# A change to a kernel

A Trainium2 kernel in raw Bass. Each change is traced through the code before it is run; then its result is given, and at the end why.

## The inputs

From the reference program:

~~~python
kernel_name = 'mk_adj_resnorm_d2_adj_r2_0a8c50'
~~~

The reference program's inputs, by name, type and shape:

~~~text
x: float32 [8, 1024, 512]
adj: float32 [8, 1024, 1024]
L0_gnn_mean_relation: float32 [4]
L0_gnn_precision_relation: float32 [4]
L0_gnn_W: float32 [4, 128, 512]
L1_gnn_router_w: float32 [512, 4]
L1_gnn_router_b: float32 [4]
L1_gnn_expert_w: float32 [4, 512, 512]
L1_gnn_bn_gamma: float32 [4, 512]
L1_gnn_bn_beta: float32 [4, 512]
~~~

## The kernel

This version passes the check below. Parts that the changes do not touch are left out, as marked.

~~~python
from contextlib import ExitStack
import concourse.bass as bass
from concourse import mybir
ALU = mybir.AluOpType
ACT = mybir.ActivationFunctionType
F32 = mybir.dt.float32
F16 = mybir.dt.float16
I32 = mybir.dt.int32
AX_X = mybir.AxisListType.X
P = 128
LN_EPS = 1e-5
BN_EPS = 1e-5
# ... lines 13 to 15 left out
ADJ_SCALE = 2.0 ** 10
X1_SCALE = 2.0 ** 8
OUT_EPS = LN_EPS * X1_SCALE ** 2
Z_SCALE = 2.0
W_SCALE = 2.0 ** 8
SOLO = 2
OTHERS = (0, 1, 3)
COLUMN = {0: 0, 1: 1, 3: 2, 2: 3}
ADJ_RING = 3
X_RING = 10
RING = 6
Z_LAG = 10
O_LAG = 14
def wait(eng, sem, value):
    if value > 0:
        eng.wait_ge(sem, value)
def gnn_program(nc, x, adj, mean_rel, prec_rel, w0, router_w, router_b, expert_w, gamma, beta, x1_spill,
                out_spill, w_planes, out):
    NB, NR, D = x.shape
    NK = mean_rel.shape[0]
    E = expert_w.shape[0]
    T = NR // P
    C = D // P
    G = 4
    HALF = NR // 2
    TILES = NB * T
    KW = D // NK
    LAST = TILES + O_LAG + 2
    KEPT = TILES - O_LAG - 1
    assert T == 8 and C == 4 and NK == 4 and HALF == 512 and KW == P and E == 4
    with ExitStack() as ctx:
        def sb(name, shape, dt=F32):
            return ctx.enter_context(nc.sbuf_tensor(name, shape, dt))
        def sem(name):
            return ctx.enter_context(nc.semaphore(name))
        def sems(name, n):
            return [sem(f"{name}{i}") for i in range(n)]
        adj_in = sb("adj_in", [P, ADJ_RING, NR])
# ... lines 54 to 57 left out
        w0T = sb("w0T", [P, 2, C, D], F16)
        x_turn = sb("x_turn", [P, 2, 2, 2, C, P], F16)
        adj_cut = sb("adj_cut", [P, 2, 2, NR], F16)
        wgt = sb("wgt", [P, 2, NK - 1, NR])
        zT = sb("zT", [P, 2, 2, C, HALF], F16)
        o_stage = sb("o_stage", [P, 2, HALF])
        ident = sb("ident", [P, P])
        ones = sb("ones", [1, P])
        ones_h = sb("ones_h", [P, 2], F16)
# ... lines 67 to 73 stand in the diff
        rest = sb("rest", [P, 1])
        y_stat = sb("y_stat", [P, 2, 6])
        y_mv = sb("y_mv", [P, 2, 2, 2])
        neg_mean = sb("neg_mean", [P, 2, 2])
        rstd = sb("rstd", [P, 2, 2])
        o_stat = sb("o_stat", [P, 2, C, 2, 6])
        o_mv = sb("o_mv", [P, NB, C, 2])
# ... lines 81 to 88 left out
        sc_int = sb("sc_int", [1, 2], I32)
        hot_row = sb("hot_row", [1, NB, E])
        hot = sb("hot", [P, NB, E])
        hot_part = sb("hot_part", [P, NB, E])
        gamT = sb("gamT", [P, E, C])
        betT = sb("betT", [P, E, C])
        e_sum = sb("e_sum", [P, E, 2 * C])
# ... lines 96 to 106 stand in the diff
        ps_o = ctx.enter_context(nc.psum_tensor("ps_o", [P, 512], F32))
        ps_s = ctx.enter_context(nc.psum_tensor("ps_s", [P, 512], F32))
        tot = ps_t[:].rearrange("p a n -> p (a n)")
# ... lines 110 to 112 left out
        x1_stored, o_stored = sems("x1_stored", X_RING // 2), sems("o_stored", 2)
        w_landed, w0_landed = sem("w_landed"), sem("w0_landed")
        experts_landed, planes_stored = sems("experts_landed", E), sem("planes_stored")
# ... lines 116 to 130 stand in the diff
        pool_half, pool_var, pool_rstd = sem("pool_half"), sem("pool_var"), sem("pool_rstd")
        pool_as, pool_ah, pool_al = (sem(f"pool_{k}") for k in ("as", "ah", "al"))
        pool_xs, pool_xh, pool_xl = (sem(f"pool_{k}") for k in ("xs", "xh", "xl"))
        pool_neg, pool_x1, pool_1h, pool_1l = (sem(f"pool_{k}") for k in ("neg", "x1", "1h", "1l"))
        o_back, x1_back, y_stored = (sems(name, RING) for name in ("o_back", "x1_back", "y_stored"))
        xT, x_cut = x_turn[:, 0], x_turn[:, 1]
        def flat(tensor, names):
            return tensor.rearrange(f"p {names} -> p ({names})")
        PART = T * D // 2
        wgt_flat = flat(wgt[:], "a k n")
        adjT_flat = flat(adjT[:], "a h t n").bitcast(F32)
        x1p_flat = flat(x1p[:], "a h t n").bitcast(F32)
        zT_flat = flat(zT[:], "a h c n").bitcast(F32)
        def part(whole, i, at=0):
            return whole[:, at + i * PART:at + (i + 1) * PART]
# ... lines 146 to 152 stand in the diff
                   [part(wgt_flat, 0), flat(adj_cut[:], "a h n").bitcast(F32)],
                   [flat(x_turn[:], "s a h c n").bitcast(F32), flat(w0T[:], "a c n").bitcast(F32)],
                   parts(adjT_flat, 2),
                   parts(adjT_flat, 4),
                   [part(x1p_flat, 3), flat(w_sel[:], "a c n").bitcast(F32)]]
        y_areas = [None,
                   parts(adjT_flat, 0),
                   parts(x1p_flat, 0),
                   [part(flat(adj_in[:], "a n"), 0), part(x1p_flat, 2)],
                   parts(adjT_flat, 6),
# ... lines 163 to 169 stand in the diff
        def y_row(i, t):
            return y_buf[i][t // G][:, t % G, :]
        early_in = flat(adjT[:, 1], "h t n").bitcast(F32).rearrange("p (e n) -> p e n", e=E)
        late_in = flat(w_sel[:], "a c n").bitcast(F32)
        plane_buf = [flat(x1p[:, 1], "h t n").rearrange("p (e a n) -> p e a n", e=2, a=2),
                     flat(zT[:], "a h c n").rearrange("p (e a n) -> p e a n", e=2, a=2)]
# ... lines 176 to 186 left out
        def landed(sems_, n):
            return sems_[n % RING], n // RING * 32 + (32 if n % RING else 0)
        END_ROWS = NB * T - G
        def even_rows(j):
            return (j + 1) // 2 if j <= END_ROWS else END_ROWS // 2 + j - END_ROWS
        def is_even(j):
            return j % 2 == 0 or j >= END_ROWS
        def second_bank(u):
            return u > KEPT and u % 2 == 1
        def ps_out(u):
            return ps_t[:, 0, :] if second_bank(u) else ps_o[:]
        def out_unit(u):
            half, k = u % T // G, u % G
# ... lines 200 to 206 stand in the diff
            adj_tiles = adj.rearrange("b (t p) n -> (b t) p n", p=P)
            x_tiles = x.rearrange("b (t p) n -> (b t) p n", p=P)
            x1_pairs = x1_spill.rearrange("b (g t p) n -> (b g) p t n", t=2, p=P)
            def load_adj(m):
                wait(sp, act_solo, m - ADJ_RING + 1)
                sp.dma_start(adj_in[:, m % ADJ_RING, :], adj_tiles[m]).then_inc(adj_landed[m % ADJ_RING], 16)
# ... lines 213 to 218 left out
            def turn_adj(m):
# ... lines 220 to 222 left out
                if t == 0:
                    wait(sp, pe_z, (b - 2) * T + G)
                if t == G:
                    wait(sp, pe_z, (b - 2) * T + T)
                sp.wait_ge(pool_al, m + 1)
                sp.dma_start_transpose(adjT[:, b % 2, :, :, t * P:(t + 1) * P].rearrange("p h t n -> p (h t) n"),
                                       flat(adj_cut[:, m % 2], "h n")).then_inc(adj_turned[m % 2], 16)
            def turn_x(m):
                wait(sp, pe_h, m - 1)
                sp.wait_ge(pool_xl, m + 1)
                sp.dma_start_transpose(xT[:, m % 2].rearrange("p h c n -> p (h c) n"),
                                       flat(x_cut[:, m % 2], "h c n")).then_inc(x_turned[m % 2], 16)
# ... lines 235 to 240 stand in the diff
            load_adj(1)
            load_x(1)
            load_x(2)
# ... lines 244 to 249 left out
            for n in range(LAST):
                b, u = n // T, n - O_LAG
                if n % 2 == 0 and 0 <= n - 4 < TILES - T:
                    pair = (n - 4) // 2
                    sp.wait_ge(pool_x1, 2 * pair + 2)
                    at = 2 * pair % X_RING
# ... lines 256 to 270 left out
                if 0 <= u - 1 < KEPT:
                    half, k = (u - 1) % T // G, (u - 1) % G
                    sp.wait_ge(act_o, u)
                    dst = out_spill.rearrange("b (c p) n -> b c p n", p=P)[(u - 1) // T, k, :, half * HALF:(half + 1) * HALF]
# ... lines 275 to 288 left out
            def fetch_o(n):
                i, b = n % RING, batch_of(n)
                if n == 1:
                    sp.wait_ge(o_stored[0], KEPT // 2 * 16 + 16)
                    sp.wait_ge(dve_ws, NK * (TILES - 1))
                    for half in (slice(0, HALF // 2), slice(HALF // 2, HALF)):
                        sp.dma_start(o_chunk(i, 0)[:, half], out_spill[b, 0:P, half]).then_inc(o_back[i], 16)
                elif 1 < n < NB:
                    if n == 2:
                        sp.wait_ge(pe_h, TILES)
                    elif n == 3:
                        sp.wait_ge(pe_z, TILES - T)
                    elif n == 4:
                        sp.wait_ge(pe_z, TILES)
                    elif n == 5:
                        sp.wait_ge(pe_o, TILES)
                    else:
                        sp.wait_ge(pe_back, (n - RING + 1) * T)
                        wait(sp, *landed(o_back, n - RING))
                    for k in range(2):
                        sp.wait_ge(o_stored[k], (b + 1) * T * 8)
                    for h in range(2):
                        src = out_spill.rearrange("b (h c p) n -> b h p c n", h=2, p=P)[b, h]
# ... lines 312 to 327 stand in the diff
                    sp.wait_ge(act_solo, TILES)
                elif n in (1, 2):
                    sp.wait_ge(pe_z, TILES - T)
                for pair in range(b * G, (b + 1) * G):
                    sp.wait_ge(x1_stored[pair % 5], 16 * (pair // 5 + 1))
                for g in range(2):
# ... lines 334 to 346 stand in the diff
        def _(pool):
            g = nc.gpsimd
            def cut_adj(m):
                tile, cut = adj_in[:, m % ADJ_RING, :], adj_cut[:, m % 2]
                pool.wait_ge(adj_landed[m % ADJ_RING], 16 * (m // ADJ_RING + 1))
                g.tensor_scalar(tile, tile, ADJ_SCALE, 1.0, ALU.mult, ALU.mult).then_inc(pool_as, 1)
                pool.wait_ge(pool_as, m + 1)
                wait(pool, adj_turned[m % 2], 16 * (m // 2))
                g.tensor_scalar(cut[:, 0, :], tile, 1.0, 1.0, ALU.mult, ALU.mult).then_inc(pool_ah, 1)
                pool.wait_ge(pool_ah, m + 1)
                g.tensor_tensor(cut[:, 1, :], tile, cut[:, 0, :], ALU.subtract).then_inc(pool_al, 1)
# ... lines 358 to 366 left out
            def norm_pair(p):
# ... lines 368 to 376 left out
                for m in (2 * p, 2 * p + 1):
                    b, t = m // T, m % T
                    row = x_in[:, m % X_RING, :]
# ... lines 380 to 382 left out
                    if t == 0:
                        wait(pool, pe_z, (b - 1) * T)
                        if b == 1:
                            pool.wait_ge(planes_stored, 16 * E)
                    g.tensor_scalar(x1p[:, b % 2, 0, t, :], row, 1.0, 1.0, ALU.mult, ALU.mult).then_inc(pool_1h, 1)
                    pool.wait_ge(pool_1h, m + 1)
                    g.tensor_tensor(x1p[:, b % 2, 1, t, :], row, x1p[:, b % 2, 0, t, :], ALU.subtract).then_inc(pool_1l, 1)
            g.memset(minus_half[:], -0.5).then_inc(pool_half, 1)
            g.memset(ident[:], 0.0).then_inc(pool_const, 1)
            pool.wait_ge(pool_const, 1)
# ... lines 393 to 398 stand in the diff
            for n in range(TILES + 4):
                if n + 1 < TILES:
                    cut_adj(n + 1)
                if n + 2 < TILES:
# ... lines 403 to 469 stand in the diff
            def weigh_others(n):
                act.wait_ge(act_sq, NK * n + NK - 1)
                w = flat(wgt[:, n % 2], "k n")
                s.activation(w, w, ACT.Exp, scale=-1.0).then_inc(act_w, 1)
            def weigh_solo(n):
                act.wait_ge(act_sq, NK * n + NK)
                wait(act, dve_ws, NK * n - 1)
                s.activation(tot, adj_in[:, n % ADJ_RING, :], ACT.Exp, scale=-1.0).then_inc(act_solo, 1)
            def sum_reciprocal(m):
                act.wait_ge(dve_tot, 3 * m + 3)
                s.activation(tot, tot, ACT.Ln, scale=SUM_SCALE).then_inc(act_ln, 1)
                act.wait_ge(act_ln, m + 1)
                s.activation(tot, tot, ACT.Exp, scale=-1.0).then_inc(act_rec, 1)
            for n in range(LAST):
                if n < TILES:
                    act.wait_ge(pool_as, n + 1)
# ... lines 486 to 492 stand in the diff
                    act.wait_ge(experts_landed[e], 16)
                    s.activation(planes(e)[:, 0, part_], expert_in(e)[:, part_], ACT.Copy, scale=W_SCALE).then_inc(act_whi, 1)
                u = n - Z_LAG - 1
                if 0 <= u < TILES:
                    half, k = u % T // G, u % G
                    act.wait_ge(pe_z, u + 1)
                    if k == 0:
                        wait(act, pe_o, u - G)
                    if u == 0:
                        act.wait_ge(planes_stored, 16 * E)
                    s.activation(zT[:, 0, half, k, :], ps_z[:, u % 2, :], ACT.Copy,
                                 scale=Z_SCALE / (ADJ_SCALE * X1_SCALE)).then_inc(act_z, 1)
                u = n - O_LAG - 1
                if 0 <= u < TILES:
                    k = u % G
                    act.wait_ge(pe_o, u + 1)
                    if u >= KEPT:
                        act.wait_ge(dve_ws, NK * (TILES if u // T == NB - 1 else TILES - 1))
                        for j in range(2):
                            act.wait_ge(adj_turned[j], 16 * TILES // 2)
# ... lines 513 to 524 stand in the diff
                    for c in range(C):
                        act.wait_ge(pe_w0, c + 1)
                        s.activation(w0T[:, 0, c, :], w0_banks[c], ACT.Copy, scale=W0_SCALE).then_inc(act_w0, 1)
# ... lines 528 to 558 stand in the diff
                if n < NB:
                    relu(n, (0, 1))
                if 0 <= n - 2:
                    odd_squares(n - 2, 1)
                if n < NB:
# ... lines 564 to 595 stand in the diff
                    v.scalar_tensor_tensor(out=w0T[:, 1, c, :], in0=w0_banks[c], scalar=W0_SCALE, in1=w0T[:, 0, c, :],
                                           op0=ALU.mult, op1=ALU.subtract).then_inc(dve_w0, 1)
                dve.wait_ge(router_landed, 32)
# ... lines 599 to 602 left out
            done = [0]
            def then(ins):
                done[0] += 1
                ins.then_inc(dve_bn, 1)
                dve.wait_ge(dve_bn, done[0])
            def expert_shares():
                dve.wait_ge(pe_hot, 1)
                then(v.tensor_copy(hot[:], ps_s[:, 64:64 + NB * E].rearrange("p (b e) -> p b e", b=NB)))
                then(v.tensor_reduce(e_cnt[:], hot[:].rearrange("p b e -> p e b"), AX_X, ALU.add))
                then(v.tensor_scalar(e_cnt[:], e_cnt[:], 1.0 / NR, None, ALU.max))
                then(v.reciprocal(e_cnt[:], e_cnt[:]))
                for b in range(NB):
                    last = v.tensor_tensor(hot_part[:, b, :], hot[:, b, :], e_cnt[:], ALU.mult)
                then(last)
# ... lines 617 to 622 stand in the diff
                b = n // T - 1
                if k == 0:
                    dve.wait_ge(pe_score, b + 1)
                    step = v.scalar_tensor_tensor(out=sc, in0=ps_s[0:1, 8:8 + E], scalar=1.0 / (NR * X1_SCALE),
                                                  in1=rb[:], op0=ALU.mult, op1=ALU.add)
                else:
                    dve.wait_ge(dve_routing, 4 * b + k)
                if k == 1:
                    step = v.reduce_max(sc_max[:], sc, AX_X)
# ... lines 632 to 642 left out
            def low_z(u):
                dve.wait_ge(act_z, u + 1)
                half, k = u % T // G, u % G
                v.scalar_tensor_tensor(out=zT[:, 1, half, k, :], in0=ps_z[:, u % 2, :],
                                       scalar=Z_SCALE / (ADJ_SCALE * X1_SCALE), in1=zT[:, 0, half, k, :],
                                       op0=ALU.mult, op1=ALU.subtract).then_inc(dve_z, 1)
            def y_stats(m):
                dve.wait_ge(dve_y, m + 1)
                v.bn_stats(y_stat[:, m % 2, :], x_in[:, m % X_RING, :]).then_inc(dve_stat, 1)
            def y_mean_var(m):
                dve.wait_ge(dve_stat, m + 1)
                wait(dve, pool_x1, m // 2 * 2 - 2)
                v.memset(pad, 0.0)
# ... lines 656 to 663 stand in the diff
                    for c in range(C):
                        last = v.bn_aggr(o_mv[:, b, c, :], o_stat[:, b % 2, c, :, :].rearrange("p h s -> p (h s)"))
                    last.then_inc(dve_omv, 1)
            def row_sums(m):
                dve.wait_ge(act_rec, m + 1)
                for j in range(NK - 1):
                    v.scalar_tensor_tensor(out=wgt[:, m % 2, j, :], in0=wgt[:, m % 2, j, :],
                                           scalar=SUM_SCALE / W0_SCALE, in1=tot, op0=ALU.mult, op1=ALU.mult,
                                           accum_out=wsum[:, m % 2, j:j + 1]).then_inc(dve_ws, 1)
                    route(m + 1, j)
                dve.wait_ge(dve_ws, NK * m + NK - 1)
# ... lines 675 to 679 left out
            def weighted(m):
# ... lines 681 to 683 left out
                row = x_in[:, m % X_RING, :]
                for k in range(NK):
                    f = slice(k * KW, (k + 1) * KW)
                    last = v.scalar_tensor_tensor(out=row[:, f], in0=ps_h[:, m % 2, f],
# ... lines 688 to 698 left out
            for n in range(LAST):
# ... lines 700 to 712 left out
                if n % T == 3 and 0 < n // T <= NB:
# ... lines 714 to 717 left out
                    v.tensor_tensor(sumT[:], sumT[:], ps_s[:, C:2 * C], ALU.add).then_inc(dve_sumT, 1)
# ... lines 719 to 721 left out
                else:
                    for k in range(5):
                        route(n, k)
                if n < TILES:
                    sums(n)
                if n == 0:
# ... lines 728 to 771 stand in the diff
                if j == NB * T - 1:
                    dve.wait_ge(dve_mv2, d)
                v.memset(pad, 0.0)
                v.bn_aggr(r_mv[:, j // T % 4, j % T, :], y_stat[:, d % 2, :]).then_inc(dve_mv2, 1)
            dve.wait_ge(pool_1l, TILES)
            dve.wait_ge(dve_mv, TILES)
            for j in range(NB * T + 2):
                if j < NB * T:
# ... lines 780 to 786 stand in the diff
                    if is_even(j):
                        v.tensor_tensor(row, ps_y[t % 4], row, ALU.add).then_inc(dve_y2, 1)
                    else:
                        v.scalar_tensor_tensor(out=row, in0=ps_y[t % 4], scalar=1.0, in1=row, op0=ALU.mult, op1=ALU.add,
                                               accum_out=r_mv[:, n % 4, t, 0:1]).then_inc(dve_y2, 1)
                if 0 <= j - 1 < NB * T and is_even(j - 1):
# ... lines 793 to 798 stand in the diff
            PRODUCTS = ((0, 0), (0, 1), (1, 0))
            pe.wait_ge(pool_const, 2)
            pe.wait_ge(w0_landed, 16)
            for c in range(C):
                for n in range(NK):
                    last = te.transpose(w0_banks[c][:, n * P:(n + 1) * P], w0_in[:, n, c * P:(c + 1) * P], ident[:])
                last.then_inc(pe_w0, 1)
            pe.wait_ge(dve_w0, C + 2)
            def mean(b, half):
                for c in range(C):
                    for t in range(half * G, (half + 1) * G):
                        for side in range(2):
                            at = half * C + c
                            last = te.matmul(ps_s[:, at:at + 1], x1p[:, b % 2, side, t, c * P:(c + 1) * P], ones_h[:, 0:1],
                                             start=(t % G + side == 0), stop=(t % G == G - 1 and side == 1))
                return last
            def h_product(n):
                pe.wait_ge(x_turned[n % 2], 16 * (n // 2 + 1))
                wait(pe, dve_y, n - 1)
                for c in range(C):
                    for i, (left, right) in enumerate(PRODUCTS):
                        last = te.matmul(ps_h[:, n % 2, :], xT[:, n % 2, left, c, :], w0T[:, right, c, :],
                                         start=(c + i == 0), stop=(c == C - 1 and i == 2))
                last.then_inc(pe_h, 1)
            def z_product(u):
                b, half, k = u // T, u % T // G, u % G
# ... lines 825 to 830 left out
                for t in range(T):
                    for i, (left, right) in enumerate(PRODUCTS):
                        last = te.matmul(ps_z[:, u % 2, :], x1p[:, b % 2, left, t, k * P:(k + 1) * P],
# ... lines 834 to 836 left out
            def o_product(u):
                half, k = u % T // G, u % G
# ... lines 839 to 845 left out
                for c in range(C):
                    for i, (left, right) in enumerate(PRODUCTS):
                        last = te.matmul(ps_out(u), w_sel[:, left, c, k * P:(k + 1) * P], zT[:, right, half, c, :],
                                         start=(c + i == 0), stop=(c == C - 1 and i == 2))
                last.then_inc(pe_o, 1)
            for n in range(LAST):
                if n % T == 4 and 0 < n // T <= NB:
                    b = n // T - 1
                    pe.wait_ge(dve_sumT, 2 * b + 2)
                    for c in range(C):
                        last = te.matmul(ps_s[0:1, 8:8 + E], sumT[:, c:c + 1], rw[:, c, :],
# ... lines 857 to 868 left out
                if n % T == 6 and 0 <= n - 6 < TILES:
                    b = n // T
                    pe.wait_ge(pool_1l, b * T + G)
                    wait(pe, dve_route, b)
                    mean(b, 0)
# ... lines 874 to 882 stand in the diff
                                            ident[:])
                    last.then_inc(pe_back, 1)
_INS = ['x', 'adj', 'L0_gnn_mean_relation', 'L0_gnn_precision_relation', 'L0_gnn_W', 'L1_gnn_router_w',
        'L1_gnn_router_b', 'L1_gnn_expert_w', 'L1_gnn_bn_gamma', 'L1_gnn_bn_beta']
def kernel(**inputs):
# ... lines 888 to 897 left out
    nb, rows, width = inputs['x'].shape
    x1_spill = nc.dram_tensor("x1_spill", (nb, rows, width), F32, kind="Internal").ap()
    out_spill = nc.dram_tensor("out_spill", (nb, width, rows), F32, kind="Internal").ap()
# ... lines 901 to 906 left out
~~~

## The check

Each version is built for the chip and then run in the instruction-level simulator with its race detector on. The run must end, and the outputs must be finite and agree with the reference within bounds. A version can fail by a data race, a semaphore race, a deadlock, NaN or inf, wrong values, a read of memory that it has not written, or a refusal by the build. The simulator fills memory that was never written with NaN and refuses most reads of bytes that still belong to an earlier tile.

## Change 1, to the kernel above

~~~diff
--- before.py
+++ after.py
@@ -67,7 +67,7 @@
         neg_mu = sb("neg_mu", [P, NK])
         two_var = sb("two_var", [P, NK])
         root = sb("root", [P, NK])
-        root_sq = sb("root_sq", [P, NK])
+        spread_of = sb("spread_of", [P, NK])
         eps = sb("eps", [P, 3])
         minus_half = sb("minus_half", [P, T])
         wsum = sb("wsum", [P, 2, NK])
@@ -96,11 +96,10 @@
         e_cnt = sb("e_cnt", [P, E])
         e_sq = sb("e_sq", [P, E, C])
         e_lnv = sb("e_lnv", [P, E, C])
-        e_scale = sb("e_scale", [P, E, C])
-        e_bias = sb("e_bias", [P, E, C])
-        b_scale = sb("b_scale", [P, NB, C])
-        b_bias = sb("b_bias", [P, NB, C])
-        eps_bn, pad = (eps[:, k:k + 1] for k in range(2))
+        e_part = sb("e_part", [P, E, 2 * C])
+        e_sb = sb("e_sb", [P, E, 2 * C])
+        b_sb = sb("b_sb", [P, NB, 2 * C])
+        eps_bn, eps_out, pad = (eps[:, k:k + 1] for k in range(3))
         ps_t = ctx.enter_context(nc.psum_tensor("ps_t", [P, 2, 512], F32))
         ps_z = ctx.enter_context(nc.psum_tensor("ps_z", [P, 2, 512], F32))
         ps_h = ctx.enter_context(nc.psum_tensor("ps_h", [P, 2, 512], F32))
@@ -116,15 +115,17 @@
         gauss_landed, router_landed, bn_landed = sem("gauss_landed"), sem("router_landed"), sem("bn_landed")
         pe_h, pe_z, pe_o = (sem(f"pe_{k}") for k in ("h", "z", "o"))
         pe_mean, pe_score, pe_w0, pe_hot, pe_back = (sem(f"pe_{k}") for k in ("mean", "score", "w0", "hot", "back"))
-        act_root, act_sq, act_w, act_solo = (sem(f"act_{k}") for k in ("root", "sq", "w", "solo"))
+        act_sq, act_w, act_solo = (sem(f"act_{k}") for k in ("sq", "w", "solo"))
         act_ln, act_rec, act_z, act_o = (sem(f"act_{k}") for k in ("ln", "rec", "z", "o"))
         act_w0 = sem("act_w0")
         act_bn, act_relu, act_ssq, act_out = (sem(f"act_{k}") for k in ("bn", "relu", "ssq", "out"))
-        pool_odd, pool_even, pool_std, pool_out = (sem(f"pool_{k}") for k in ("odd", "even", "std", "out"))
+        pool_small, pool_std, pool_out = (sem(f"pool_{k}") for k in ("small", "std", "out"))
+        act_last, dve_out = sem("act_last"), sem("dve_out")
         dve_tot, dve_ws, dve_rest, dve_y, dve_stat, dve_mv = (
             sem(f"dve_{k}") for k in ("tot", "ws", "rest", "y", "stat", "mv"))
         dve_z, dve_ostat, dve_omv, dve_sumT = (sem(f"dve_{k}") for k in ("z", "ostat", "omv", "sumT"))
-        dve_routing, dve_route, dve_alpha, dve_const = (sem(f"dve_{k}") for k in ("routing", "route", "alpha", "const"))
+        dve_routing, dve_route = sem("dve_routing"), sem("dve_route")
+        pool_alpha, pool_gauss = sem("pool_alpha"), sem("pool_gauss")
         dve_w0, dve_wlo, dve_bn = sem("dve_w0"), sem("dve_wlo"), sem("dve_bn")
         dve_y2, dve_stat2, dve_mv2 = (sem(f"dve_{k}") for k in ("y2", "stat2", "mv2"))
         act_whi, pool_const, pool_nmr = sem("act_whi"), sem("pool_const"), sem("pool_nmr")
@@ -146,7 +147,7 @@
         def parts(whole, i):
             return [part(whole, i), part(whole, i + 1)]
         r_mv = adj_in[:, 2, 0:8 * T].rearrange("p (i t s) -> p i t s", i=4, s=2)
-        r_neg, r_std, r_nmr = (adj_in[:, 2, k * 4 * T:(k + 1) * 4 * T].rearrange("p (i t) -> p i t", i=4) for k in (2, 3, 4))
+        r_std, r_nmr = (adj_in[:, 2, k * 4 * T:(k + 1) * 4 * T].rearrange("p (i t) -> p i t", i=4) for k in (2, 3))
         FIRST_KEPT = (TILES - T) % X_RING
         assert FIRST_KEPT + G == X_RING
         o_areas = [parts(wgt_flat, 1),
@@ -163,7 +164,7 @@
                    parts(zT_flat, 0)]
         o_buf = [[h.rearrange("p (c n) -> p c n", c=C // 2) for h in o] for o in o_areas]
         y_buf = [[x_in[:, FIRST_KEPT:X_RING, :], x_in[:, 0:G, :]]] + [
-            [h.rearrange("p (t n) -> p t n", t=G) for h in y] for y in y_areas[1:]]
+            [h.rearrange("p (t n) -> p t n", t=G) for h in y] for y in y_areas[1:] + o_areas[2:4]]
         bn_a = o_stage[:, 1, 0:2 * NB * C * E]
         def o_chunk(i, k):
             return o_buf[i][k // 2][:, k % 2, :]
@@ -200,7 +201,7 @@
             if u >= KEPT:
                 return o_chunk(0 if u // T == NB - 1 else 1, k)[:, half * HALF:(half + 1) * HALF]
             return o_stage[:, k % 2, :]
-        BN_VAR, BN_DONE = 12, 19
+        BN_VAR, BN_DONE, BN_ALL = 16, 21, 23
         block = ctx.enter_context(nc.Block())
         @block.sync
         def _(sp):
@@ -235,6 +236,7 @@
             def load_expert(e):
                 sp.dma_start(expert_in(e).rearrange("p (c k) -> p c k", c=C),
                              expert_w.rearrange("e (c p) k -> e p c k", p=P)[e]).then_inc(experts_landed[e], 16)
+            sp.dma_start(two_var[:], prec_rel.rearrange("(o k) -> o k", o=1).broadcast_to([P, NK])).then_inc(gauss_landed, 16)
             load_adj(0)
             load_x(0)
             sp.dma_start(w0_in, w0.rearrange("n o d -> o n d")).then_inc(w0_landed, 16)
@@ -312,16 +314,18 @@
                         sp.dma_start(o_buf[i][h], src).then_inc(o_back[i], 16)
             def store_y(n):
                 for g in range(2):
-                    sp.wait_ge(pool_out, min(n * T + (g + 1) * G, (NB - 2) * T + G + (n == NB - 1) * (G + g * 2)))
-                    if n >= NB - 2 and g == 1:
-                        sp.wait_ge(act_out, G if n == NB - 2 else G + 2)
+                    if n < NB - 2 or g == 0:
+                        sp.wait_ge(pool_out, n * T + (g + 1) * G - (G if n == NB - 1 else 0))
+                    elif n == NB - 2:
+                        sp.wait_ge(act_out, G)
+                    else:
+                        sp.wait_ge(dve_out, G)
                     dst = out.rearrange("b (g t p) n -> b g p t n", g=2, p=P)[batch_of(n), g]
-                    sp.dma_start(dst, y_buf[n % RING][g]).then_inc(y_stored[n % RING], 16)
+                    sp.dma_start(dst, y_buf[n][g]).then_inc(y_stored[n % RING], 16)
             def fetch_x1(n):
                 i, b = n % RING, batch_of(n)
                 if n >= RING:
-                    sp.wait_ge(y_stored[i], 32)
-                    wait(sp, *landed(x1_back, n - RING))
+                    sp.wait_ge(pe_back, (n - RING + 3) * T)
                 elif n == 5:
                     sp.wait_ge(pe_o, TILES)
                 elif n == 3:
@@ -334,13 +338,20 @@
                     if n == 3 and g == 1:
                         sp.wait_ge(pe_z, TILES)
                     src = x1_spill.rearrange("b (g t p) n -> b g p t n", g=2, p=P)[b, g]
-                    sp.dma_start(y_buf[i][g], src).then_inc(x1_back[i], 16)
-            for n in range(NB + RING):
+                    sp.dma_start(y_buf[n][g], src).then_inc(x1_back[i], 16)
+            for n in range(RING):
                 fetch_o(n)
-                if 0 <= n - RING < NB:
-                    store_y(n - RING)
-                if 0 < n < NB:
+                if n > 0:
                     fetch_x1(n)
+            fetch_o(6)
+            store_y(0)
+            fetch_o(7)
+            store_y(1)
+            fetch_x1(6)
+            store_y(2)
+            fetch_x1(7)
+            for n in range(3, NB):
+                store_y(n)
             for i in range(RING):
                 sp.wait_ge(y_stored[i], len(range(i, NB, RING)) * 32)
         @block.gpsimd
@@ -393,6 +404,17 @@
             g.affine_select(out=ident[:], in_=ident[:], compare_op=ALU.not_equal, fill=1.0, base=0,
                             pattern=[[-1, P]], channel_multiplier=1).then_inc(pool_const, 1)
             g.iota(iota_i[:], pattern=[[1, E]], base=0, channel_multiplier=0).then_inc(pool_const, 1)
+            pool.wait_ge(gauss_landed, 32)
+            pool.wait_ge(pool_half, 1)
+            g.tensor_tensor(two_var[:], two_var[:], two_var[:], ALU.mult).then_inc(pool_alpha, 1)
+            pool.wait_ge(pool_alpha, 1)
+            g.tensor_scalar(two_var[:], two_var[:], 1e-14, 2.0, ALU.add, ALU.mult).then_inc(pool_alpha, 1)
+            pool.wait_ge(pool_alpha, 2)
+            g.tensor_tensor(root[:], two_var[:], minus_half[:, 0:NK], ALU.pow).then_inc(pool_alpha, 1)
+            g.tensor_scalar(neg_mu[:], neg_mu[:], -1.0, 1.0, ALU.mult, ALU.mult).then_inc(pool_alpha, 1)
+            pool.wait_ge(pool_alpha, 4)
+            g.tensor_scalar(spread_of[:], root[:], 1.0 / ADJ_SCALE, 1.0, ALU.mult, ALU.mult).then_inc(pool_gauss, 1)
+            g.tensor_tensor(neg_mu[:], neg_mu[:], root[:], ALU.mult).then_inc(pool_gauss, 1)
             cut_adj(0)
             cut_x(0)
             cut_x(1)
@@ -403,67 +425,50 @@
                     cut_x(n + 2)
                 if n % 2 == 1 and 0 <= n - 3 < TILES:
                     norm_pair((n - 3) // 2)
-            def odd_means(n, h):
-                rows = slice(h * G + 1, h * G + G, 2)
-                pool.wait_ge(dve_y2, n * T + h * G + G)
-                g.tensor_scalar(r_neg[:, n % 4, rows], r_mv[:, n % 4, rows, 0], -1.0 / D, 1.0,
-                                ALU.mult, ALU.mult).then_inc(pool_odd, 1)
             smalls = [0, 0]
             def inverse_std(n, first, last):
                 at, even, odd = n % 4, slice(first, last, 2), slice(first + 1, last, 2)
-                if n * T + first == END_ROWS:
-                    even, odd = slice(first, last), None
                 pool.wait_ge(dve_mv2, even_rows(n * T + last))
-                g.tensor_scalar(r_neg[:, at, even], r_mv[:, at, even, 0], -1.0, 1.0, ALU.mult, ALU.mult).then_inc(pool_even, 1)
-                g.tensor_scalar(r_std[:, at, even], r_mv[:, at, even, 1], 1.0, OUT_EPS, ALU.mult, ALU.add).then_inc(pool_even, 1)
-                smalls[0] += 2
-                if odd:
-                    pool.wait_ge(act_ssq, n * T + last - even_rows(n * T + last))
-                    g.tensor_scalar(r_std[:, at, odd], r_mv[:, at, odd, 1], 1.0 / D, OUT_EPS, ALU.mult, ALU.add).then_inc(pool_even, 1)
-                    smalls[0] += 1
-                pool.wait_ge(pool_even, smalls[0])
+                g.tensor_scalar(r_std[:, at, even], r_mv[:, at, even, 1], 1.0, OUT_EPS, ALU.mult, ALU.add).then_inc(pool_small, 1)
+                pool.wait_ge(act_ssq, n * G + last // 2)
+                g.tensor_scalar(r_std[:, at, odd], r_mv[:, at, odd, 1], float(D) ** -3, OUT_EPS, ALU.mult, ALU.add).then_inc(pool_small, 1)
+                g.tensor_scalar(r_mv[:, at, odd, 0], r_mv[:, at, odd, 0], 1.0 / D, 1.0, ALU.mult, ALU.mult).then_inc(pool_small, 1)
+                smalls[0] += 3
+                pool.wait_ge(pool_small, smalls[0])
                 g.tensor_tensor(r_std[:, at, first:last], r_std[:, at, first:last], minus_half[:, 0:last - first],
                                 ALU.pow).then_inc(pool_std, 1)
                 smalls[1] += 1
                 pool.wait_ge(pool_std, smalls[1])
             def minus_mean_over_std(n, first, last):
-                rows = slice(first, last)
-                g.tensor_tensor(r_nmr[:, n % 4, rows], r_neg[:, n % 4, rows], r_std[:, n % 4, rows], ALU.mult).then_inc(pool_nmr, 1)
+                at, rows = n % 4, slice(first, last)
+                g.tensor_tensor(r_nmr[:, at, rows], r_mv[:, at, rows, 0], r_std[:, at, rows], ALU.mult).then_inc(pool_nmr, 1)
+                pool.wait_ge(pool_nmr, 1)
+                g.tensor_scalar(r_nmr[:, at, rows], r_nmr[:, at, rows], -1.0, 1.0, ALU.mult, ALU.mult).then_inc(pool_nmr, 1)
             def norm_rows(n, rows):
                 for t in rows:
-                    row = y_row(n % RING, t)
-                    g.tensor_scalar(row, row, r_neg[:, n % 4, t:t + 1], r_std[:, n % 4, t:t + 1],
-                                    ALU.add, ALU.mult).then_inc(pool_out, 1)
+                    row = y_row(n, t)
+                    g.tensor_scalar(row, row, r_mv[:, n % 4, t, 0:1], r_std[:, n % 4, t:t + 1],
+                                    ALU.subtract, ALU.mult).then_inc(pool_out, 1)
             for n in range(NB):
-                odd_means(n, 0)
-                if n > 0:
-                    inverse_std(n - 1, 0, T)
-                    if n == NB - 1:
-                        minus_mean_over_std(n - 1, G, T)
-                    norm_rows(n - 1, range(0, G))
-                if n < NB - 1:
-                    odd_means(n, 1)
+                if n in (0, NB - 1):
+                    inverse_std(n, 0, G)
+                    norm_rows(n, range(0, G))
+                if n == 0:
+                    inverse_std(n, G, T)
+                    norm_rows(n, range(G, T))
                 if 0 < n < NB - 1:
-                    norm_rows(n - 1, range(G, T))
-            inverse_std(NB - 1, 0, G)
-            norm_rows(NB - 1, range(0, G))
-            inverse_std(NB - 1, G, T)
-            minus_mean_over_std(NB - 1, T - 2, T)
-            norm_rows(NB - 1, range(G, T - 2))
+                    inverse_std(n, 0, T)
+                    if n == NB - 2:
+                        minus_mean_over_std(n, G, T)
+                    norm_rows(n, range(0, G if n == NB - 2 else T))
         @block.scalar
         def _(act):
             s = nc.scalar
-            act.dma_start(two_var[:], prec_rel.rearrange("(o k) -> o k", o=1).broadcast_to([P, NK])).then_inc(gauss_landed, 16)
             act.dma_start(neg_mu[:], mean_rel.rearrange("(o k) -> o k", o=1).broadcast_to([P, NK])).then_inc(gauss_landed, 16)
             s.preload_act_table_set("natural_log_exp_and_others")
-            act.wait_ge(dve_alpha, 2)
-            s.activation(root_sq[:], two_var[:], ACT.Ln).then_inc(act_root, 1)
-            act.wait_ge(act_root, 1)
-            s.activation(root[:], root_sq[:], ACT.Exp, scale=-0.5).then_inc(act_root, 1)
-            act.wait_ge(dve_const, 3)
             spread = [act.alloc_register(f"spread{k}") for k in range(NK)]
-            for k in range(NK):
-                act.reg_load(spread[k], root_sq[0:1, k:k + 1].bitcast(I32))
+            def load_spread(k):
+                act.reg_load(spread[k], spread_of[0:1, k:k + 1].bitcast(I32))
             def square(n, k, to):
                 s.activation(to, adj_in[:, n % ADJ_RING, :], ACT.Square, bias=neg_mu[:, k:k + 1],
                              scale=spread[k]).then_inc(act_sq, 1)
@@ -486,7 +491,11 @@
                     wait(act, dve_ws, NK * (n - 1))
                     if n == 1:
                         act.wait_ge(pe_w0, C)
+                    if n == 0:
+                        act.wait_ge(pool_gauss, 2)
                     for j, k in enumerate(OTHERS):
+                        if n == 0:
+                            load_spread(k)
                         square(n, k, wgt[:, n % 2, j, :])
                 if 1 <= n <= 2 * E:
                     e, part_ = expert_half(n - 1)
@@ -513,12 +522,16 @@
                     else:
                         wait(act, o_stored[k % 2], u // 2 * 16)
                         wait(act, dve_ostat, u - 1)
-                    s.activation(out_unit(u), ps_out(u), ACT.Copy, scale=1.0 / (Z_SCALE * W_SCALE)).then_inc(act_o, 1)
+                    if u == TILES - 1:
+                        act.wait_ge(dve_ostat, TILES)
+                    s.activation(out_unit(u), ps_out(u), ACT.Copy).then_inc(act_o, 1)
                 if 0 <= n - 1 < TILES:
                     sum_reciprocal(n - 1)
                 if n < TILES:
                     weigh_others(n)
                     act.wait_ge(pool_al, n + 1)
+                    if n == 0:
+                        load_spread(SOLO)
                     square(n, SOLO, adj_in[:, n % ADJ_RING, :])
                     weigh_solo(n)
                 if n == 0:
@@ -528,31 +541,33 @@
             act.wait_ge(dve_bn, BN_VAR)
             s.activation(e_lnv[:], e_sq[:], ACT.Ln, bias=eps_bn).then_inc(act_bn, 1)
             act.wait_ge(act_bn, 1)
-            s.activation(e_scale[:], e_lnv[:], ACT.Exp, scale=-0.5).then_inc(act_bn, 1)
+            s.activation(e_sb[:, :, 0:C], e_lnv[:], ACT.Exp, scale=-0.5).then_inc(act_bn, 1)
             act.wait_ge(dve_bn, BN_DONE)
             def relu(n, chunks):
                 i, b = n % RING, batch_of(n)
+                if n == 1:
+                    act.wait_ge(dve_bn, BN_ALL)
                 if chunks[0] == 0:
                     wait(act, act_o, TILES if n < 2 else 0)
                     wait(act, *landed(o_back, n))
                 pieces = [slice(0, NR)]
                 if n == 0:
                     chunks = range(C) if chunks[0] == 0 else ()
-                    pieces = [slice(0, HALF), slice(HALF, NR)]
+                    pieces = [slice(0, P), slice(P, HALF), slice(HALF, NR)]
                 for piece in pieces:
                     for k in chunks:
                         s.activation(o_chunk(i, k)[:, piece], o_chunk(i, k)[:, piece], ACT.Relu,
-                                     bias=b_bias[:, b, k:k + 1], scale=b_scale[:, b, k:k + 1]).then_inc(act_relu, 1)
+                                     bias=b_sb[:, b, C + k:C + k + 1], scale=b_sb[:, b, k:k + 1]).then_inc(act_relu, 1)
             def odd_squares(n, h):
-                act.wait_ge(pool_odd, 2 * n + h + 1)
                 for t in (h * G + 1, h * G + 3):
                     k = n * G + t // 2
+                    act.wait_ge(dve_y2, n * T + t + 1)
                     wait(act, act_ssq, k - 1)
-                    s.activation(ps_z[:, k % 2, :], y_row(n % RING, t), ACT.Square, bias=r_neg[:, n % 4, t:t + 1],
-                                 accum_out=r_mv[:, n % 4, t, 1:2]).then_inc(act_ssq, 1)
+                    s.activation(ps_z[:, k % 2, :], y_row(n, t), ACT.Square, bias=r_mv[:, n % 4, t, 0:1],
+                                 scale=-float(D), accum_out=r_mv[:, n % 4, t, 1:2]).then_inc(act_ssq, 1)
             def norm(n, rows):
                 for t in rows:
-                    row = y_row(n % RING, t)
+                    row = y_row(n, t)
                     s.activation(row, row, ACT.Identity, bias=r_nmr[:, n % 4, t:t + 1],
                                  scale=r_std[:, n % 4, t:t + 1]).then_inc(act_out, 1)
             for n in range(NB + 1):
@@ -564,32 +579,19 @@
                     relu(n, (2, 3))
                 if 0 <= n - 1:
                     odd_squares(n - 1, 0)
-            act.wait_ge(pool_nmr, 1)
+            act.wait_ge(pool_nmr, 2)
             norm(NB - 2, range(G, T))
-            act.wait_ge(pool_nmr, 2)
-            norm(NB - 1, range(T - 2, T))
+            act.wait_ge(dve_mv2, even_rows(NB * T))
+            s.activation(r_nmr[:, 3, G:T], r_mv[:, 3, G:T, 1], ACT.Ln, bias=eps_out).then_inc(act_last, 1)
+            act.wait_ge(act_last, 1)
+            s.activation(r_std[:, 3, G:T], r_nmr[:, 3, G:T], ACT.Exp, scale=-0.5).then_inc(act_last, 1)
         @block.vector
         def _(dve):
             v = nc.vector
             v.memset(ones[:], 1.0)
             v.memset(ones_h[:], 1.0)
-            v.memset(eps_bn, BN_EPS)
-            dve.wait_ge(gauss_landed, 32)
-            v.tensor_tensor(two_var[:], two_var[:], two_var[:], ALU.mult).then_inc(dve_alpha, 1)
-            dve.wait_ge(dve_alpha, 1)
-            v.tensor_scalar(two_var[:], two_var[:], 1e-14, 2.0, ALU.add, ALU.mult).then_inc(dve_alpha, 1)
-            dve.wait_ge(act_root, 2)
-            v.tensor_tensor(root_sq[:], root[:], root[:], ALU.mult).then_inc(dve_alpha, 1)
-            dve.wait_ge(dve_alpha, 3)
-            v.tensor_tensor(root_sq[:], root_sq[:], two_var[:], ALU.mult).then_inc(dve_alpha, 1)
-            dve.wait_ge(dve_alpha, 4)
-            v.tensor_scalar(root_sq[:], root_sq[:], -0.5, 1.5, ALU.mult, ALU.add).then_inc(dve_alpha, 1)
-            dve.wait_ge(dve_alpha, 5)
-            v.tensor_tensor(root[:], root[:], root_sq[:], ALU.mult).then_inc(dve_const, 1)
-            dve.wait_ge(dve_const, 1)
-            v.scalar_tensor_tensor(out=neg_mu[:], in0=neg_mu[:], scalar=-1.0, in1=root[:],
-                                   op0=ALU.mult, op1=ALU.mult).then_inc(dve_const, 1)
-            v.tensor_scalar(root_sq[:], root[:], 1.0 / ADJ_SCALE, None, ALU.mult).then_inc(dve_const, 1)
+            v.memset(eps_bn, BN_EPS * (Z_SCALE * W_SCALE) ** 2)
+            v.memset(eps_out, OUT_EPS)
             def split_w0():
                 for c in range(C):
                     dve.wait_ge(act_w0, c + 1)
@@ -617,6 +619,21 @@
                 dve.wait_ge(bn_landed, 16 * 2 * C)
                 v.tensor_scalar(betT[:], betT[:], X1_SCALE, None, ALU.mult)
                 then(v.tensor_scalar(gamT[:], gamT[:], X1_SCALE, None, ALU.mult))
+            def expert_partial():
+                older = NB - 1
+                dve.wait_ge(dve_omv, older)
+                dve.wait_ge(o_stored[1], KEPT // 2 * 16)
+                mean, square = o_mv[:, 0:older, :, 0], bn_a[:, 0:older * C].rearrange("p (b c) -> p b c", b=older)
+                then(v.tensor_tensor(square, mean, mean, ALU.mult))
+                then(v.tensor_tensor(o_mv[:, 0:older, :, 1], o_mv[:, 0:older, :, 1], square, ALU.add))
+                for e in range(E):
+                    prod = bn_a[:, e * older * C * 2:(e + 1) * older * C * 2].rearrange("p (k b) -> p k b", b=older)
+                    last = v.tensor_tensor(prod, o_mv[:, 0:older].rearrange("p b c s -> p (c s) b"),
+                                           hot_part[:, 0:older, e].rearrange("p (o b) -> p o b", o=1)
+                                           .broadcast_to([P, 2 * C, older]), ALU.mult)
+                then(last)
+                then(v.tensor_reduce(e_part[:].rearrange("p e k -> p (e k)"),
+                                     bn_a[:, 0:older * 2 * C * E].rearrange("p (k b) -> p k b", b=older), AX_X, ALU.add))
             def route(n, k):
                 if n % T != 4 or not 0 < n // T <= NB:
                     return
@@ -656,8 +673,11 @@
                 v.bn_aggr(y_mv[:, m // 2 % 2, m % 2, :], y_stat[:, m % 2, :]).then_inc(dve_mv, 1)
             def o_stats(u):
                 b, half, k = u // T, u % T // G, u % G
-                dve.wait_ge(act_o, u + 1)
-                v.bn_stats(o_stat[:, b % 2, k, half, :], out_unit(u)).then_inc(dve_ostat, 1)
+                if u == TILES - 1:
+                    dve.wait_ge(pe_o, u + 1)
+                else:
+                    dve.wait_ge(act_o, u + 1)
+                v.bn_stats(o_stat[:, b % 2, k, half, :], ps_out(u) if u == TILES - 1 else out_unit(u)).then_inc(dve_ostat, 1)
                 if half == 1 and k == 3:
                     dve.wait_ge(dve_ostat, u + 1)
                     v.memset(pad, 0.0)
@@ -728,44 +748,43 @@
                     split_w0()
                 if n == TILES + 6:
                     expert_shares()
+                if n == TILES + 7:
+                    expert_partial()
             dve.wait_ge(dve_omv, NB)
-            dve.wait_ge(o_stored[1], KEPT // 2 * 16)
-            mean = o_mv[:, :, :, 0]
-            then(v.tensor_tensor(bn_a[:, 0:NB * C].rearrange("p (b c) -> p b c", b=NB), mean, mean, ALU.mult))
-            then(v.tensor_tensor(o_mv[:, :, :, 1], o_mv[:, :, :, 1],
-                                 bn_a[:, 0:NB * C].rearrange("p (b c) -> p b c", b=NB), ALU.add))
-            for e in range(E):
-                prod = bn_a[:, e * NB * C * 2:(e + 1) * NB * C * 2].rearrange("p (k b) -> p k b", b=NB)
-                last = v.tensor_tensor(prod, o_mv[:].rearrange("p b c s -> p (c s) b"),
-                                       hot_part[:, :, e].rearrange("p (o b) -> p o b", o=1).broadcast_to([P, 2 * C, NB]),
-                                       ALU.mult)
-            then(last)
-            then(v.tensor_reduce(e_sum[:].rearrange("p e k -> p (e k)"), bn_a.rearrange("p (k b) -> p k b", b=NB),
-                                 AX_X, ALU.add))
+            newest = o_mv[:, NB - 1]
+            then(v.tensor_tensor(bn_a[:, 0:C], newest[:, :, 0], newest[:, :, 0], ALU.mult))
+            then(v.tensor_tensor(newest[:, :, 1], newest[:, :, 1], bn_a[:, 0:C], ALU.add))
+            then(v.tensor_tensor(e_sum[:], flat(newest, "c s").rearrange("p (o k) -> p o k", o=1).broadcast_to([P, E, 2 * C]),
+                                 hot_part[:, NB - 1, :].rearrange("p (e o) -> p e o", o=1).broadcast_to([P, E, 2 * C]),
+                                 ALU.mult))
+            then(v.tensor_tensor(e_sum[:], e_sum[:], e_part[:], ALU.add))
             e_mean = e_sum[:].rearrange("p e (c s) -> p e c s", s=2)[:, :, :, 0]
             e_msq = e_sum[:].rearrange("p e (c s) -> p e c s", s=2)[:, :, :, 1]
-            then(v.tensor_tensor(e_bias[:], e_mean, e_mean, ALU.mult))
-            then(v.tensor_tensor(e_sq[:], e_msq, e_bias[:], ALU.subtract))
+            e_scale, e_bias = e_sb[:, :, 0:C], e_sb[:, :, C:2 * C]
+            then(v.tensor_tensor(e_bias, e_mean, e_mean, ALU.mult))
+            then(v.tensor_tensor(e_sq[:], e_msq, e_bias, ALU.subtract))
             assert done[0] == BN_VAR
             dve.wait_ge(act_bn, 2)
-            then(v.tensor_tensor(e_scale[:], e_scale[:], gamT[:], ALU.mult))
-            then(v.tensor_tensor(e_bias[:], e_mean, e_scale[:], ALU.mult))
-            then(v.tensor_tensor(e_bias[:], betT[:], e_bias[:], ALU.subtract))
-            for e_val, b_val in ((e_scale, b_scale), (e_bias, b_bias)):
-                for c in range(C):
-                    last = v.tensor_tensor(bn_a[:, c * NB * E:(c + 1) * NB * E].rearrange("p (b e) -> p b e", b=NB),
-                                           hot[:], e_val[:, :, c].rearrange("p (o e) -> p o e", o=1)
-                                           .broadcast_to([P, NB, E]), ALU.mult)
-                then(last)
-                then(v.tensor_reduce(b_val[:].rearrange("p b c -> p c b"),
-                                     bn_a[:, 0:C * NB * E].rearrange("p (c b e) -> p c b e", c=C, b=NB),
-                                     AX_X, ALU.add))
+            then(v.tensor_tensor(e_scale, e_scale, gamT[:], ALU.mult))
+            then(v.tensor_tensor(e_bias, e_mean, e_scale, ALU.mult))
+            then(v.tensor_tensor(e_bias, betT[:], e_bias, ALU.subtract))
+            def batch_shares(first, last):
+                count = last - first
+                prod = bn_a[:, 0:count * 2 * C * E].rearrange("p (b k e) -> p b k e", k=2 * C, e=E)
+                of_expert = e_sb[:].rearrange("p e k -> p k e").rearrange("p (o k) e -> p o k e", o=1)
+                of_batch = hot[:, first:last, :].rearrange("p b (o e) -> p b o e", o=1)
+                then(v.tensor_tensor(prod, of_expert.broadcast_to([P, count, 2 * C, E]),
+                                     of_batch.broadcast_to([P, count, 2 * C, E]), ALU.mult))
+                then(v.tensor_reduce(b_sb[:, first:last, :], prod, AX_X, ALU.add))
+            batch_shares(NB - 1, NB)
             assert done[0] == BN_DONE
+            batch_shares(0, NB - 1)
+            assert done[0] == BN_ALL
             def tail_stats(j):
                 d = even_rows(j)
                 dve.wait_ge(dve_y2, j + 1)
                 wait(dve, dve_mv2, d - 1)
-                v.bn_stats(y_stat[:, d % 2, :], y_row(j // T % RING, j % T)).then_inc(dve_stat2, 1)
+                v.bn_stats(y_stat[:, d % 2, :], y_row(j // T, j % T)).then_inc(dve_stat2, 1)
             def tail_mean_var(j):
                 d = even_rows(j)
                 dve.wait_ge(dve_stat2, d + 1)
@@ -780,7 +799,7 @@
                     n, t = j // T, j % T
                     if t == 0:
                         wait(dve, *landed(x1_back, n))
-                    row = y_row(n % RING, t)
+                    row = y_row(n, t)
                     if t == 0:
                         wait(dve, pool_out, (n - 3) * T)
                     dve.wait_ge(pe_back, j + 1)
@@ -793,6 +812,10 @@
                     tail_stats(j - 1)
                 if 0 <= j - 2 and is_even(j - 2):
                     tail_mean_var(j - 2)
+            dve.wait_ge(act_last, 2)
+            for t in range(G, T):
+                row = y_row(NB - 1, t)
+                v.tensor_scalar(row, row, r_mv[:, 3, t, 0:1], r_std[:, 3, t:t + 1], ALU.subtract, ALU.mult).then_inc(dve_out, 1)
         @block.tensor
         def _(pe):
             te = nc.tensor
@@ -874,9 +897,11 @@
             for n in range(NB):
                 for t in range(T):
                     if t == 0:
-                        pe.wait_ge(act_relu, C if n == 0 else C * n + 2 * C)
-                    if n == 0 and t == T // 2:
+                        pe.wait_ge(act_relu, C if n == 0 else C * n + 3 * C)
+                    if n == 0 and t == 1:
                         pe.wait_ge(act_relu, 2 * C)
+                    if n == 0 and t == G:
+                        pe.wait_ge(act_relu, 3 * C)
                     wait(pe, dve_y2, n * T + t - 3)
                     for c in range(C):
                         last = te.transpose(ps_y[t % 4][:, c * P:(c + 1) * P], o_chunk(n % RING, c)[:, t * P:(t + 1) * P],
~~~

### Trace

1. Hunks in order.
   - Buffers: `root_sq` becomes `spread_of`. `e_scale/e_bias/b_scale/b_bias` become `e_part/e_sb/b_sb`. `eps` is split into three columns.
   - Semaphores: five names go (`act_root`, `pool_odd`, `pool_even`, `dve_alpha`, `dve_const`) and five come.
   - `r_neg` disappears, and `r_std`, `r_nmr` move in `adj_in[:,2]`.
   - `y_buf` gets entries 6 and 7 from `o_areas[2:4]`. BN constants become 16/21/23.
   - SP: `two_var` load, `store_y`, `fetch_x1` and the tail order change.
   - Pool: Gaussian constants, `inverse_std`, norms.
   - ACT: spread loads, unscaled output copy, split first relu, squares, final Ln/Exp.
   - DVE: constants removed, `expert_partial`, `o_stats` of the last unit, `batch_shares`, final rows.
   - PE: new `act_relu` thresholds.

2. Sizes. T=8. Slot 3 is hard-coded for `n = NB - 1`, and `y_buf` has 6+2=8 entries, so the code fits NB=8, TILES=64, KEPT=49, END_ROWS=60. Removed buffers are 64+64+128+128=384 bytes per partition and added ones 128+128+256=512, so growth is 128 bytes. The full total cannot be formed because declarations are left out.

3. Gaussian constants. `gauss_landed` gets 16 from SP and 16 from ACT, and the only wait is for the sum, 32. Pool also waits `pool_half` 1. `two_var` is squared (alpha 1, waited), then gets +1e-14 and ×2 (alpha 2, waited). `root` is a pow with -0.5 (alpha 3), `neg_mu` is negated (alpha 4), and 4 is waited. `spread_of` and `neg_mu*root` then raise `pool_gauss` to 2. ACT waits `pool_gauss` 2 before the first `load_spread(k)`; SOLO is loaded later in n=0 behind the same wait. All four registers are set before use.

4. Does the removed DVE block carry a wait something else needs? It ordered only `two_var`, `root`, `root_sq` and `neg_mu`, now Pool's (`root_sq` as `spread_of`). `ones_h` and `eps_bn` are memset before DVE instructions whose semaphores their readers wait on. No loss appears in the printed lines.

5. BN counts. `expert_shares` has 5 + 1 `then` calls = 6, `expert_partial` 4 → 10. The tail has 4 → 14, then `e_bias` and `e_sq` → 16 = BN_VAR. Three more make 19, `batch_shares(7,8)` 21, `batch_shares(0,7)` 23. Every assertion holds.

6. Can `expert_partial` at n=TILES+7=71 wait on DVE's own later work? It needs `dve_omv` 7, raised by `o_stats(55)`. LAST is 80, so unit 63 must run by n=79, a lag of at most 16, and unit 55 by n=71. The partial stands at the end of the body, so the increment precedes it. The call line is left out, but the loop bound limits it. `o_stored[1]` needs 24*16=384: stored odd units 1..47 are 24. No cycle.

7. `bn_a` has 2*8*4*4=256 floats in `o_stage[:,1]`. Partial products use 4*56=224, with the squares in 0:28 consumed behind a `then`. `batch_shares` uses 7*32=224. Units ≥49 go to `o_chunk`, so ACT no longer writes this half. The newest batch is weighted by `hot_part[:,7]` and added to `e_part`, so the sum covers all eight. The three-free-dimension operands match the Trainium skill's three 3-D patterns for `tensor_tensor`, if partitions count apart as its operand encoding says.

8. Is the dropped output scale harmful? Outputs are 512 times larger, and `eps_bn` is multiplied by 512². So the inverse deviation is 1/512 of before, and scale*out and mean*scale keep their values. Spilled and kept units are all unscaled, and so is the PSUM read by `o_stats(63)`.

9. Unit 63 lies in `ps_t[:,0]`. DVE waits `pe_o` 64 and reads; ACT waits `dve_ostat` 64 and then copies. The Trainium skill makes even two reads of one bank and quadrant a collision, and this wait separates them. `o_stats(62)` needs only `act_o` 63, issued before ACT's blocking wait, so no deadlock.

10. `b_sb` rows: batch 7 is ready at 21 and relu(0) reads it; relu(1) waits 23. Writing `b_sb[:,0:7]` meanwhile touches other bytes. `batch_of` is left out, but `out_unit` puts batch 7 in buffer 0. Relu 0 gives 3 pieces × 4 = 12 increments: columns 0:128, 128:512, 512:1024. PE waits 4 at t=0, 8 at t=1, 12 at t=4, and for n≥1 4n+12: 16 at n=1, 40 at n=7. These match.

11. Odd rows. DVE accumulates the sum S. ACT waits `dve_y2` n*8+t+1 and squares S-512y, accumulating 512³·var. Pool waits `act_ssq` n*4+last//2, multiplies by 512^-3, and only then turns S into S/512. For n=7, last=4 the wait is 30 = 28+2, and ACT produces exactly 30. Even waits: `even_rows(8)`=4, `even_rows(60)`=30. The `pool_small` wait covers all three operations before pow and norm.

12. Slot reuse at n=7: DVE waits `pool_out` 32, so norms of n=3 are finished. `r_nmr` of n=6 is product then negation, and ACT waits 2. For rows 60..63 ACT waits `dve_mv2` 34=30+4, computes Ln with `eps_out`, waits, then Exp. DVE waits `act_last` 2 and writes four rows. Means there come from `bn_aggr`, already divided.

13. Stores. `pool_out` totals 48 after n=5, 52 after n=6 and 56 after n=7; waits for g=0 are 52 and 56. g=1 waits `act_out` 4 and `dve_out` 4. All are reached.

14. Do new y buffers hit live o buffers? `y_buf[6]` is `x_turn`/`w0T`, o buffer 2; `fetch_x1(6)` waits `pe_back` 24, the end of transposes of n=2. `y_buf[7]` is o buffer 3, wait 32. Later `fetch_o(6)` and `(7)` use buffers 0 and 1.

15. Removed waits on `x1_back`: fetch 7 shares `x1_back[1]` with fetch 1. Could its increments meet the wait for 32? PE's row 31 waits `dve_y2` 28, and DVE passed `x1_back[1]`≥32 at row 8, so fetch 7 follows. `x1_back[0]` serves only fetch 6, wait 32. `y_stored` is waited only at full totals.

16. SP order: `store_y(0)` needs squares in ACT iteration 2, whose relu input is already fetched. `store_y(1)` needs iteration 3, `store_y(2)` iteration 4, also fetched. From the compute engines `fetch_o(7)` needs only `pe_back` 16. No cycle closes.

17. No fault is found. The riskiest access is the refill of o buffers 2 and 3 as y buffers, closed by `sp.wait_ge(pe_back, (n - RING + 3) * T)`. What remains is the unformed SBUF total with 128 added bytes. The forecast is a pass.

Verdict before the run: it passes the check (chance of passing: 83 in 100).

### Result

The version passed the check.

## Why change 1 passed

A near version failed with a data race:

~~~text
PsumBankConflict: PSUM bank conflict (core 0): Activation READ(ps_t) and the earlier DVE READ(ps_t) both use PSUM bank 0, partitions 0-31, and nothing orders them: the earlier instruction is DVE instruction #1226 and engine Activation is only synchronized with DVE instructions through #1221.
Prior Instruction I-6627 : DVE BNStats wait:S[pe_o]>=64 out=[dt.float32@o_stat_set+90:[[96, 128], [1, 6]]] in=[dt.float32@ps_t_set:[[1024, 128], [1, 512]]]  update:S[dve_ostat]++1
[cut]
~~~

From that version to this one:

~~~diff
--- before.py
+++ after.py
@@ -523,4 +523,6 @@
                         wait(act, o_stored[k % 2], u // 2 * 16)
                         wait(act, dve_ostat, u - 1)
+                    if u == TILES - 1:
+                        act.wait_ge(dve_ostat, TILES)
                     s.activation(out_unit(u), ps_out(u), ACT.Copy).then_inc(act_o, 1)
                 if 0 <= n - 1 < TILES:
~~~

The easiest place to break is unit 63, the last output unit. The change makes `o_stats` wait `pe_o` 64 and read `ps_out(63)`, which is `ps_t[:, 0, :]`. Without the two added lines, ACT's copy out of the same bank waits on `pe_o`, in `act.wait_ge(pe_o, u + 1)`, and its other printed waits (`dve_ws`, `adj_turned`) do not cover DVE's read of the bank. Both engines could then read the bank at once after the same matmul. In the kernel before the change, `dve.wait_ge(act_o, u + 1)` put DVE behind the copy, and DVE read the copied unit in SBUF.

Here `if u == TILES - 1: act.wait_ge(dve_ostat, TILES)` puts the copy behind the statistics. DVE's read needs only `pe_o`, and `o_stats(62)` needs `act_o` 63, which ACT issues before it blocks, so no cycle forms.

The near version lacks exactly these two lines. Its message names the pair: `DVE BNStats wait:S[pe_o]>=64` on `ps_t`, DVE instruction #1226, against Activation READ(ps_t), with ACT synchronized only through #1221. The rule comes from the Trainium skill's PSUM page and from the message: two engines may not touch one bank and quadrant at once, reads included. The page reports error 1004 and mostly wrong data for such reads, so the near version would likely be harmed on a chip (not run).

The trace in hindsight. The forecast was right. Step 9 decided it: it found both readers of `ps_t[:,0]`, applied the rule that two reads collide, and closed the case with ACT's wait for `dve_ostat` 64, the line the near version lacks. The BN counts 16, 21 and 23, the relu waits 4, 8, 12 and 40, and the `pool_out` values 52 and 56 all recount. Step 6 rested on the left-out call of `o_stats` and inferred its place from LAST = 80. Steps 2 and 17 left the SBUF total open. The result settles both: the build accepted the space and the run ended.

To carry over. When a reader is moved from an SBUF copy back to the PSUM source, check that its engine and the copying engine are ordered on that bank, even though both only read. Then check that the new wait closes no cycle with the waits of earlier units.
